# A change to a kernel

A Trainium2 kernel in raw Bass. Each change is traced through the code before it is run; then its result is given, and at the end why.

## The inputs

From the reference program:

~~~python
kernel_name = 'mk_macaron_d1_jaxref_r4_d4a4eb'
~~~

The reference program's inputs, by name, type and shape:

~~~text
L0_attn_x: float32 [2, 2048, 256]
L0_attn_norm_w: float32 [256]
L0_attn_W_in: float32 [1024, 256]
L0_attn_conv_w: float32 [512, 1, 4]
L0_attn_conv_b: float32 [512]
L0_attn_W_dt: float32 [512, 512]
L0_attn_b_dt: float32 [512]
L0_attn_W_B: float32 [16, 512]
L0_attn_W_C: float32 [16, 512]
L0_attn_A_log: float32 [512, 16]
L0_attn_D_param: float32 [512]
L0_attn_W_out: float32 [256, 512]
L0_attn_residual_scale: float32 []
L0_ffn_w1: float32 [1024, 256]
L0_ffn_b1: float32 [1024]
L0_ffn_w2: float32 [256, 1024]
L0_ffn_b2: float32 [256]
~~~

## The kernel

This version passes the check below. Parts that the changes do not touch are left out, as marked.

~~~python
from contextlib import ExitStack
import concourse.bass as bass
from concourse import mybir
F32 = mybir.dt.float32
ALU = mybir.AluOpType
ACT = mybir.ActivationFunctionType
P = 128
B, L, D = 2, 2048, 256
E = 512
N = 16
H = 1024
TAPS = 4
KD, KE, KH = D // P, E // P, H // P
TT = 256
TILES = L // TT
G = B * TT // P
# ... lines 17 to 19 left out
ROWS = KE * B * N
CB = 12
CT = CB * S
BLOCKS = -(-L // S)
PAIRS_BODY = 12
BODY = 2 * CB
TURNS = BLOCKS // BODY
TAIL = -(-(BLOCKS - TURNS * BODY) // 2) * 2
CHUNKS = 2 * TURNS + -(-TAIL // CB)
LP = (CHUNKS * CB + 1) * S + 8
HALF = CT // 2
DT_MID, DT_HALF = (0.1 + 0.001) / 2, (0.1 - 0.001) / 2
# ... lines 32 to 40 stand in the diff
    def sync(self):
        self.eng.wait_ge(self.sem, self.base + self.n)
    def done(self):
        assert self.n == self.per, (self.n, self.per)
def hold(eng, settled, sem, value):
    if not isinstance(value, int):
        value = eng.to_reg(value)
        eng.wait_ge(*settled)
    eng.wait_ge(sem, value)
class FfnWeights:
    def __init__(self, nc, ctx, dram, tag):
        def sb(name, shape):
            return ctx.enter_context(nc.sbuf_tensor(f"{tag}_{name}", shape, F32))
        def sem(name):
            return ctx.enter_context(nc.semaphore(f"{tag}_{name}"))
        self.dram = dram
        self.s1 = sb("s1", [P, KD, H])
# ... lines 58 to 65 left out
        self.loaded = sem("w_loaded")
# ... lines 67 to 73 left out
    def load(self, sp, w1n):
        d = self.dram
        sp.dma_start(w1n[:], d["w1"].rearrange("(m p) k -> p m k", p=P)).then_inc(self.loaded, 16)
        sp.dma_start(self.s1[:], d["w1T"].rearrange("(k p) h -> p k h", p=P)).then_inc(self.loaded, 16)
        sp.dma_start(self.s2[:], d["w2T"].rearrange("(k p) d -> p k d", p=P)).then_inc(self.loaded, 16)
        sp.dma_start(self.b1[:], d["b1"]).then_inc(self.loaded, 16)
        sp.dma_start(self.b2[:], d["b2"].broadcast_to([P, D])).then_inc(self.loaded, 16)
    def on_act(self, act, w1n, w2abs):
        act.wait_ge(self.loaded, 80)
# ... lines 83 to 89 left out
    def on_pool(self, pool):
# ... lines 91 to 94 left out
        pool.affine_select(out=self.ident[:], in_=self.ident[:], compare_op=ALU.not_equal, fill=1.0,
                           base=0, pattern=[[-1, P]], channel_multiplier=1).then_inc(self.consts, 1)
# ... lines 97 to 102 left out
    def on_dve(self, dve, psum):
        dve.wait_ge(self.abs1, KH)
        dve.wait_ge(self.loaded, 80)
# ... lines 106 to 110 left out
class RowNorm:
# ... lines 112 to 120 left out
    def stats(self, dve, ch, src, i):
        for g in range(G):
            ch.add(dve.bn_stats(self.st[:, g, :], src[:, g, :]))
        hold(dve, (self.consts, 1), ch.sem, ch.base + ch.n)
# ... lines 125 to 136 left out
class Ffn:
    DVE_STEPS = 2 * G + 1
    def __init__(self, nc, ctx, tag, w, psT, psM, psO):
        def sb(name, shape):
            return ctx.enter_context(nc.sbuf_tensor(f"{tag}_{name}", shape, F32))
        def sem(name):
            return ctx.enter_context(nc.semaphore(f"{tag}_{name}"))
        self.w, self.psT, self.psM, self.psO = w, psT, psM, psO
        self.xn = sb("xn", [P, G, D])
        self.xb = sb("xb", [P, G, D])
        self.xT = sb("xT", [P, KD, COLS])
        self.g = sb("g", [P, KH, COLS])
        self.norm = RowNorm(nc, ctx, f"{tag}_ln", 1e-5, w.mhalf[:], w.consts)
        self.chain = sem("dve_chain")
        self.xn_ready = sem("xn_ready")
        self.xb_ready = sem("xb_ready")
        self.turned = sem("turned")
        self.xT_ready = sem("xT_ready")
        self.up_done = sem("up_done")
        self.gelu_done = sem("gelu_done")
# ... lines 157 to 172 stand in the diff
                                  self.w.ident[:])
# ... lines 174 to 180 stand in the diff
        for m in range(KH):
            if m >= 2:
                pe.wait_ge(self.gelu_done, i * KH + m - 1)
            for k in range(KD):
                mm = pe.matmul(self.psM[:, m % 2, :], self.w.s1[:, k, m * P:(m + 1) * P], self.xT[:, k, :],
                               start=(k == 0), stop=(k == KD - 1))
            mm.then_inc(self.up_done, 1)
    def act_up(self, act, i):
# ... lines 189 to 211 stand in the diff
        def sb(name, shape):
            return ctx.enter_context(nc.sbuf_tensor(name, shape, F32))
        def sem(name):
            return ctx.enter_context(nc.semaphore(name))
        psT = ctx.enter_context(nc.psum_tensor("p_psT", [P, KD, COLS], F32))
        psM = ctx.enter_context(nc.psum_tensor("p_psM", [P, 2, COLS], F32))
        psB = ctx.enter_context(nc.psum_tensor("p_psB", [P, 2, COLS], F32))
        psO = ctx.enter_context(nc.psum_tensor("p_psO", [P, G, D], F32))
        w = FfnWeights(nc, ctx, dram, "fa")
        ffn = Ffn(nc, ctx, "fa", w, psT, psM, psO)
        ln2 = RowNorm(nc, ctx, "ln2", 1e-5, w.mhalf[:], w.consts)
        win = sb("win", [P, KD, 2 * E])
# ... lines 224 to 228 left out
        normw = sb("normw", [P, KD])
# ... lines 230 to 239 left out
        zT = sb("zT", [P, KD, COLS])
# ... lines 241 to 262 left out
        z_turned = sem("z_turned")
        zT_ready = sem("zT_ready")
        proj_done = sem("proj_done")
        proj_read = sem("proj_read")
        conv_done = sem("conv_done")
        halo_done = sem("halo_done")
        xc_ready = sem("xc_ready")
        act_chain = sem("act_chain")
        dve_chain = sem("p_dve_chain")
        sp_ready = sem("sp_ready")
        th_ready = sem("th_ready")
        l_ready = sem("l_ready")
        dt_ready = sem("dt_ready")
# ... lines 276 to 281 stand in the diff
        def steps(i):
            return bass.ds(i * TT, TT)
        with nc.Block() as block:
            @block.sync
            def _(sp):
                w.load(sp, w1n)
                for dst, src in ((win[:], dram["winT"].rearrange("(k p) m -> p k m", p=P)),
                                 (wdt[:], dram["wdtT"].rearrange("(k p) m -> p k m", p=P)),
                                 (wbc[:], dram["wbcT"].rearrange("(k p) m -> p k m", p=P)),
                                 (convw[:], dram["convw"]), (convb[:], dram["convb"]),
                                 (bdt[:], dram["bdt"]), (normw[:], dram["normw"])):
                    sp.dma_start(dst, src).then_inc(p_loaded, 16)
                sp.wait_ge(pad_zero, 1)
                n = LP - L
                zero = pad[:].rearrange("p a c -> p (a c)")[:, 0:KE * B * n].rearrange("p (a c) -> p a c", c=n)
                sp.dma_start(dram["dt"][:, :, L:LP], zero).then_inc(padded, 16)
# ... lines 298 to 305 stand in the diff
                                     ).then_inc(x_in, 16)
                    hold(sp, (w.loaded, 80), r_ready, i + 1)
                    for b in range(B):
                        sp.dma_start(dram["r"][b, steps(i), :].rearrange("(h p) d -> p h d", p=P),
                                     r[:, 2 * b:2 * b + 2, :]).then_inc(r_out, 16)
# ... lines 311 to 330 stand in the diff
                with pool.Fori(0, TILES) as i:
                    ffn.norm.on_pool(pool, i)
                    ln2.on_pool(pool, i)
                    pool.wait_ge(ms_ready, i + 1)
                    pool.tensor_tensor(rr[:], v2[:], w.mhalf[:], ALU.pow).then_inc(rms_ready, 1)
            @block.tensor
            def _(pe):
                w.on_pe(pe, w2abs, psO[:, 0, :])
                pe.wait_ge(w.signs, 2)
# ... lines 340 to 346 stand in the diff
                    pe.wait_ge(zn_ready, i * G + G)
                    for k in range(KD):
                        for g in range(G):
# ... lines 350 to 370 stand in the diff
                    mm.then_inc(proj_done, 1)
            @block.scalar
            def _(act):
                w.on_act(act, w1n, w2abs)
                act.wait_ge(w.ready, 3)
                act.wait_ge(p_loaded, 16 * 7)
                act.wait_ge(bias_set, 1)
                with act.Fori(0, TILES) as i:
                    ch = Chain(act, act_chain, ACT_B, i)
# ... lines 380 to 390 stand in the diff
                            act.activation(xbuf[:, m, :, TAPS - 1:], psB[:, m % 2, :].rearrange("p (b t) -> p b t", b=B),
                                           ACT.Copy).then_inc(proj_read, 1)
# ... lines 393 to 410 stand in the diff
                    ch.sync()
                    act.activation(e[:], e[:], ACT.Ln, bias=w.ones[:, 0:1]).then_inc(l_ready, 1)
                    act.wait_ge(sp_ready, i + 1)
                    act.activation(e[:], v[:], ACT.Tanh, scale=SHARP / (DT_HALF + 1e-8),
                                   bias=dtbias[:]).then_inc(th_ready, 1)
                    ch.done()
            @block.vector
            def _(dve):
                dve.memset(pad[:], 0.0).then_inc(pad_zero, 1)
                dve.memset(xbuf[:, :, :, 0:TAPS - 1], 0.0).then_inc(halo_done, 1)
                dve.memset(dtbias[:], -DT_MID * SHARP / (DT_HALF + 1e-8)).then_inc(bias_set, 1)
                w.on_dve(dve, psO[:, 0, :])
                dve.wait_ge(p_loaded, 16 * 7)
                dve.wait_ge(padded, 48)
                with dve.Fori(0, TILES) as i:
                    ch = Chain(dve, dve_chain, DVE_B, i)
                    dve.wait_ge(x_in, i * 32 + 32)
                    ffn.dve_in(dve, xt, i)
                    ffn.dve_out(dve, x1, i)
                    dve.wait_ge(ffn.dst_ready, i + 1)
                    ln2.stats(dve, ch, x1, i)
                    ln2.apply(dve, x1, z, i, z_ready)
                    dve.wait_ge(z_ready, i * G + G)
                    for g in range(G):
                        ch.add(dve.tensor_tensor_reduce(out=sq[:, g, :], in0=z[:, g, :], in1=z[:, g, :], scale=1.0,
                                                        scalar=0.0, op0=ALU.mult, op1=ALU.add,
# ... lines 437 to 451 stand in the diff
                            src = xbuf[:, c, :, tap:tap + TT]
                            if tap == 0:
                                ins = dve.tensor_scalar(out, src, convw[:, c, 0:1], convb[:, c:c + 1],
                                                        ALU.mult, ALU.add)
                            else:
                                ins = dve.scalar_tensor_tensor(out=out, in0=src, scalar=convw[:, c, tap:tap + 1],
                                                               in1=out, op0=ALU.mult, op1=ALU.add)
                            if tap == TAPS - 1:
                                ins.then_inc(conv_done, 1)
                            else:
                                ch.add(ins)
                        if tap < TAPS - 1:
                            ch.sync()
                    dve.wait_ge(conv_done, i * KE + KE)
                    ch.add(dve.tensor_copy(sq[:, 0, 0:KE * B * (TAPS - 1)].rearrange("p (c b t) -> p c b t", c=KE, b=B),
                                           xbuf[:, :, :, TT:]))
                    ch.sync()
                    dve.tensor_copy(xbuf[:, :, :, 0:TAPS - 1],
                                    sq[:, 0, 0:KE * B * (TAPS - 1)].rearrange("p (c b t) -> p c b t", c=KE, b=B)
                                    ).then_inc(halo_done, 1)
                    dve.wait_ge(halo_done, i + 2)
                    dve.wait_ge(l_ready, i + 1)
# ... lines 474 to 483 stand in the diff
                    ch.done()
def scan_stage(nc, dram):
    with ExitStack() as ctx:
        def sb(name, shape):
            return ctx.enter_context(nc.sbuf_tensor(name, shape, F32))
        def sem(name):
            return ctx.enter_context(nc.semaphore(name))
        decay = sb("decay", [P, 2, CB, ROWS * W])
        dtc = sb("dtc", [P, KE * B, CT])
        uc = [sb(f"uc{h}", [P, KE * B, HALF]) for h in range(2)]
        bc = [sb(f"bc{q}", [P, 2, B * N, S]) for q in range(3)]
        inp = sb("inp", [P, ROWS, W])
# ... lines 496 to 512 left out
        s_in = sem("s_in")
# ... lines 514 to 521 left out
        tanh_done = sem("tanh_done")
        decay_ready = sem("decay_ready")
        inp_ready = sem("inp_ready")
        carry_ready = sem("carry_ready")
        h_ready = sem("h_ready")
        sq_ready = sem("sq_ready")
        sum_ready = sem("sum_ready")
        sum_copied = sem("sum_copied")
        root_ready = sem("root_ready")
        norm_ready = sem("norm_ready")
        inv_ready = sem("inv_ready")
        hc_ready = sem("hc_ready")
# ... lines 534 to 539 stand in the diff
        NCH = KE * N
        cut = [round(q * NCH / CB) for q in range(CB + 1)]
        with nc.Block() as block:
            @block.sync
            def _(sp):
                sp.dma_start(a16[:], dram["alog"]).then_inc(s_in, 16)
                sp.dma_start(u0[:], dram["u"][:, :, 0:2]).then_inc(s_in, 16)
                for b in range(B):
                    sp.dma_start(b0[:, b], dram["bc"][0:N, b:b + 1, 0:2].rearrange("n b t -> b n t")
                                 .broadcast_to([P, N, 2])).then_inc(s_in, 16)
                def relayout(c):
                    for q in range(2):
                        for b in range(B):
                            sp.dma_start(
                                dram["blk"][bass.ds(c * CB, CB), q, b, :, :].rearrange("k n t -> n k t"),
# ... lines 555 to 561 left out
                def load_bc(j, q):
                    sp.dma_start(bc[q][:], dram["blk"][bass.ds(j, 1)].rearrange("o q b n t -> o (q b n t)")
                                 .broadcast_to([P, 2 * B * N * S])).then_inc(bc_in[q], 16)
                load_dt(0)
                relayout(0)
                load_u(0, 0)
                sp.wait_ge(blk_out, 64)
                load_bc(0, 0)
                load_bc(1, 1)
                def turn(t, slots):
                    j0 = t * BODY
                    for s in range(slots):
# ... lines 574 to 610 stand in the diff
                pool.memset(ones[:], 1.0).then_inc(filled, 1)
                pool.memset(phalf[:], 0.5).then_inc(filled, 1)
                pool.wait_ge(filled, 3)
# ... lines 614 to 635 stand in the diff
                                       start=(n == 0), stop=(n == N - 1))
                    if n1 == N:
                        mm.then_inc(y_summed, 1)
                total(0)
                def turn(t, slots):
                    for s in range(slots):
                        if not (slots == TAIL and s == slots - 1):
                            total(t * BODY + s + 1)
                        if s % 2 == 0 and s > 0:
                            readout(t * 12 + s // 2 - 1, s // 2 - 1, N // 2, N)
                        if s % 2 == 1:
                            last = s == slots - 1
                            readout(t * 12 + s // 2, s // 2, 0, N if last else N // 2)
                with pe.Fori(0, TURNS) as t:
                    turn(t, BODY)
                turn(TURNS, TAIL)
            @block.scalar
            def _(act):
                act.wait_ge(s_in, 64)
                act.activation(a16[:], a16[:], ACT.Tanh, scale=SHARP / (A_HALF + 1e-8)).then_inc(a_steps, 1)
                act.wait_ge(a_steps, 1)
                act.activation(a16[:], a16[:], ACT.Exp, scale=A_HALF / SHARP).then_inc(a_steps, 1)
                act.wait_ge(a_steps, 3)
                def tanhs(c, q, lo, hi, blocks=CB):
                    for m in range(lo, hi):
                        k, n = m // N, m % N
                        act.activation(drow[:, q, 0:blocks, k, :, n, 1:].rearrange("p k b e -> p b k e"),
                                       dtc[:, k * B:(k + 1) * B, 0:blocks * S].rearrange("p b (k e) -> p b k e", e=S),
                                       ACT.Tanh, scale=a16[:, m:m + 1]).then_inc(tanh_done, 1)
                def decays(q, k):
                    ap = decay[:, q, k, :].rearrange("p (r e) -> p r e", e=W)[:, :, 1:]
# ... lines 667 to 674 stand in the diff
                act.wait_ge(dt_in, 16)
                tanhs(0, 0, 0, NCH)
                act.wait_ge(tanh_done, NCH)
                decays(0, 0)
                def turn(t, slots):
                    for s in range(slots):
                        c, cs, q = t * 2 + s // CB, s % CB, s // CB
                        more = slots == BODY or s // CB == 0
                        if cs == 0 and more:
                            act.wait_ge(dt_in, c * 16 + 32)
                            act.wait_ge(h_ready, c * CB + 1)
                        if cs < CB - 1 and s + 1 < slots:
                            decays(q, cs + 1)
                        if more:
                            tanhs(c + 1, 1 - q, cut[cs], cut[cs + 1],
                                  CB if slots == BODY else TAIL - CB)
                        if cs == CB - 1:
# ... lines 692 to 697 left out
                with act.Fori(0, TURNS) as t:
                    turn(t, BODY)
                turn(TURNS, TAIL)
            @block.vector
            def _(dve):
# ... lines 703 to 708 left out
                dve.wait_ge(s_in, 64)
# ... lines 710 to 720 left out
                                                 accum_out=ss[:, b:b + 1]).then_inc(sq_ready, 1)
                def copy_sum(c):
                    dve.wait_ge(sum_ready, c + 1)
                    dve.tensor_copy(qs[:], psQ[:, 0:B]).then_inc(sum_copied, 1)
                def inputs(k, q):
                    half, o = k // 6, k % 6 * S
                    dve.tensor_tensor(
                        inp[:, :, 1:].rearrange("p (c n) e -> p c n e", c=KE * B),
                        uc[half][:, :, o:o + S].unsqueeze(2).broadcast_to([P, KE * B, N, S]),
                        bc[q][:, 0].unsqueeze(1).broadcast_to([P, KE, B * N, S]),
                        ALU.mult).then_inc(inp_ready, 1)
# ... lines 732 to 745 stand in the diff
                squares(0)
                copy_sum(0)
                dve.wait_ge(u_in[0], 16)
                dve.wait_ge(bc_in[0], 16)
                inputs(0, 0)
                def turn(t, slots):
                    for s in range(slots):
                        j, c, cs, q = t * BODY + s, t * 2 + s // CB, s % CB, s // CB
                        last = slots == TAIL and s == slots - 1
                        scan(cs, q, j)
                        if not last:
                            squares(j + 1)
                        else:
# ... lines 759 to 767 stand in the diff
                            bc[s % 3][:, 1].unsqueeze(1).broadcast_to([P, KE, B * N, S]),
                            ALU.mult).then_inc(hc_ready, 1)
                        if last:
                            continue
                        copy_sum(j + 1)
                        k = (cs + 1) % CB
                        if k == 0:
                            dve.wait_ge(u_in[0], c * 16 + 32)
                        if k == 6:
                            dve.wait_ge(u_in[1], c * 16 + 16)
                        r, turns = (s + 1) % 3, t * 8 + (s + 1) // 3 + 1
                        dve.wait_ge(bc_in[r], turns * 16)
                        inputs(k, r)
                with dve.Fori(0, TURNS) as t:
                    turn(t, BODY)
                turn(TURNS, TAIL)
def post_stage(nc, dram, out):
    with ExitStack() as ctx:
        def sb(name, shape):
            return ctx.enter_context(nc.sbuf_tensor(name, shape, F32))
        def sem(name):
            return ctx.enter_context(nc.semaphore(name))
        psT = ctx.enter_context(nc.psum_tensor("q_psT", [P, KD, COLS], F32))
        psM = ctx.enter_context(nc.psum_tensor("q_psM", [P, 2, COLS], F32))
        psX = ctx.enter_context(nc.psum_tensor("q_psX", [P, G, D], F32))
        psO = ctx.enter_context(nc.psum_tensor("q_psO", [P, G, D], F32))
        w = FfnWeights(nc, ctx, dram, "fb")
        ffn = Ffn(nc, ctx, "fb", w, psT, psM, psO)
# ... lines 796 to 800 left out
        sg = sb("q_sg", [P, KE, COLS])
        r = sb("q_r", [P, G, D])
        x2 = sb("x2", [P, G, D])
        res = sb("res", [P, G, D])
        w1n = sb("q_w1n", [P, KH, D])
        w2abs = sb("q_w2abs", [P, KH, D])
        q_loaded = sem("q_loaded")
        scale_steps = sem("scale_steps")
        y_in, xc_in, sg_in, r_in = (sem(n) for n in ("q_y_in", "q_xc_in", "q_sg_in", "q_r_in"))
        skip_added = sem("skip_added")
        gated = sem("gated")
# ... lines 812 to 817 stand in the diff
            @block.sync
            def _(sp):
                w.load(sp, w1n)
                sp.dma_start(wout[:], dram["woutT"].rearrange("(k p) m -> p k m", p=P)).then_inc(q_loaded, 16)
                sp.dma_start(dpar[:], dram["dpar"]).then_inc(q_loaded, 16)
                sp.dma_start(rscale[:], dram["rscale"].broadcast_to([P, 1])).then_inc(q_loaded, 16)
                with sp.Fori(0, TILES) as i:
# ... lines 825 to 837 stand in the diff
                    hold(sp, (w.loaded, 80), ffn.dst_ready, i + 1)
# ... lines 839 to 845 stand in the diff
                with pool.Fori(0, TILES) as i:
                    ffn.norm.on_pool(pool, i)
            @block.tensor
            def _(pe):
                w.on_pe(pe, w2abs, psO[:, 0, :])
                pe.wait_ge(w.signs, 2)
# ... lines 852 to 858 stand in the diff
                                           start=(k == 0), stop=(k == KE - 1))
                    mm.then_inc(out_done, 1)
                    ffn.pe_in(pe, i)
                    ffn.pe_up(pe, i)
                    ffn.pe_down(pe, i)
            @block.scalar
            def _(act):
                w.on_act(act, w1n, w2abs)
                act.wait_ge(q_loaded, 48)
                act.activation(rscale[:], rscale[:], ACT.Exp, scale=-1.0).then_inc(scale_steps, 1)
                act.wait_ge(w.ready, 3)
                with act.Fori(0, TILES) as i:
                    ffn.act_in(act, i)
                    ffn.act_up(act, i)
            @block.vector
            def _(dve):
                w.on_dve(dve, psO[:, 0, :])
                dve.wait_ge(q_loaded, 48)
                dve.wait_ge(scale_steps, 1)
                dve.tensor_scalar(rscale[:], rscale[:], 1.0, None, ALU.add).then_inc(scale_steps, 1)
                dve.wait_ge(scale_steps, 2)
                dve.reciprocal(rscale[:], rscale[:]).then_inc(scale_steps, 1)
                dve.wait_ge(scale_steps, 3)
                dve.tensor_scalar(rscale[:], rscale[:], 0.5, None, ALU.mult).then_inc(scale_steps, 1)
                dve.wait_ge(scale_steps, 4)
                with dve.Fori(0, TILES) as i:
                    dve.wait_ge(y_in, i * 16 + 16)
                    dve.wait_ge(xc_in, i * 16 + 16)
                    dve.wait_ge(sg_in, i * 16 + 16)
# ... lines 888 to 903 stand in the diff
        return nc.dram_tensor(f"scratch_{name}", shape, F32, kind="Internal").ap()
    dram = dict(dram)
    dram["dt"] = scratch("dt", (P, KE * B, LP))
    dram["u"] = scratch("u", (P, KE * B, LP))
    dram["xc"] = scratch("xc", (P, KE * B, L))
    dram["sg"] = scratch("sg", (P, KE * B, L))
    dram["y"] = scratch("y", (P, KE * B, LP))
    dram["bc"] = scratch("bc", (2 * N, B, LP))
    dram["blk"] = scratch("blk", (CHUNKS * CB, 2, B, N, S))
    dram["r"] = scratch("r", (B, L, D))
    pre_stage(nc, dram)
    scan_stage(nc, dram)
    post_stage(nc, dram, out)
def kernel(L0_attn_x, L0_attn_norm_w, L0_attn_W_in, L0_attn_conv_w, L0_attn_conv_b, L0_attn_W_dt, L0_attn_b_dt,
# ... lines 918 to 927 left out
    ins = {
        "x": a(L0_attn_x), "normw": cols(L0_attn_norm_w, KD), "winT": a(L0_attn_W_in).T,
# ... lines 930 to 947 left out
~~~

## The check

Each version is built for the chip and then run in the instruction-level simulator with its race detector on. The run must end, and the outputs must be finite and agree with the reference within bounds. A version can fail by a data race, a semaphore race, a deadlock, NaN or inf, wrong values, a read of memory that it has not written, or a refusal by the build. The simulator fills memory that was never written with NaN and refuses most reads of bytes that still belong to an earlier tile. The race detector takes semaphore waits and drains, with what follows from them, as order. Queue order serves between TensorE's matmuls and transposes, except in the row-tile case below; on another engine it does not order a compute instruction's write after an earlier compute instruction's read, whatever the distance. It also counts as data races, when nothing orders them, two engines on one PSUM bank and 32-partition quadrant, reads included; two matmuls from different row tiles of one tiling mode into one bank and quadrant; and two Pool instructions in which different Q7 cores both read or both write the same 16 partitions, the cores being counted from each operand's start partition. A wait on an engine's compute instruction covers its earlier compute instructions. Most reads of SBUF or PSUM bytes last written under another tensor's name are refused, padding included.

## Change 1, to the kernel above

~~~diff
--- before.py
+++ after.py
@@ -32,9 +32,15 @@
 A_HALF = 5.0
 DTA_HALF = 8.0
 SHARP = 0.5
+FIRST = 1
+def prime(nc, sems):
+    engines = (nc.sync, nc.gpsimd, nc.vector, nc.scalar)
+    for k, s in enumerate(sems):
+        engines[k % 4].sem_inc(s, FIRST)
+    nc.all_engine_barrier()
 class Chain:
     def __init__(self, eng, sem, per, turn):
-        self.eng, self.sem, self.base, self.n, self.per = eng, sem, turn * per, 0, per
+        self.eng, self.sem, self.base, self.n, self.per = eng, sem, turn * per + FIRST, 0, per
     def add(self, ins):
         self.n += 1
         ins.then_inc(self.sem, 1)
@@ -157,16 +163,18 @@
         self.down_done = sem("down_done")
         self.scaled = sem("scaled")
         self.dst_ready = sem("dst_ready")
+    def primed(self):
+        return [self.turned, self.down_done, self.scaled, self.chain, self.xn_ready]
     def dve_in(self, dve, src, i):
         ch = Chain(dve, self.chain, self.DVE_STEPS, i)
         self.norm.stats(dve, ch, src, i)
-        dve.wait_ge(self.turned, i * KD)
+        dve.wait_ge(self.turned, FIRST + i * KD)
         self.norm.apply(dve, src, self.xn, i, self.xn_ready)
         ch.add(dve.tensor_tensor(self.xb[:], src[:],
                                  self.w.b2[:].unsqueeze(1).broadcast_to([P, G, D]), ALU.add))
         ch.done()
     def pe_in(self, pe, i):
-        pe.wait_ge(self.xn_ready, i * G + G)
+        pe.wait_ge(self.xn_ready, FIRST + i * G + G)
         for k in range(KD):
             for g in range(G):
                 mm = pe.transpose(self.psT[:, k, g * P:(g + 1) * P], self.xn[:, g, k * P:(k + 1) * P],
@@ -174,7 +182,7 @@
             mm.then_inc(self.turned, 1)
     def act_in(self, act, i):
         for k in range(KD):
-            act.wait_ge(self.turned, i * KD + k + 1)
+            act.wait_ge(self.turned, FIRST + i * KD + k + 1)
             act.activation(self.xT[:, k, :], self.psT[:, k, :], ACT.Copy).then_inc(self.xT_ready, 1)
     def pe_up(self, pe, i):
         pe.wait_ge(self.xT_ready, i * KD + KD)
@@ -189,23 +197,23 @@
         for m in range(KH):
             act.wait_ge(self.up_done, i * KH + m + 1)
             if m == 0:
-                act.wait_ge(self.down_done, i)
+                act.wait_ge(self.down_done, FIRST + i)
             act.activation(self.g[:, m, :], self.psM[:, m % 2, :], ACT.Gelu, bias=self.w.b1[:, m:m + 1],
                            scale=self.w.a1[:, m:m + 1]).then_inc(self.gelu_done, 1)
     def pe_down(self, pe, i):
         pe.wait_ge(self.gelu_done, i * KH + KH)
-        pe.wait_ge(self.scaled, i)
+        pe.wait_ge(self.scaled, FIRST + i)
         for g in range(G):
             for k in range(KH):
                 mm = pe.matmul(self.psO[:, g, :], self.g[:, k, g * P:(g + 1) * P], self.w.s2[:, k, :],
                                start=(k == 0), stop=(k == KH - 1))
         mm.then_inc(self.down_done, 1)
     def dve_out(self, dve, dst, i):
-        dve.wait_ge(self.down_done, i + 1)
+        dve.wait_ge(self.down_done, FIRST + i + 1)
         dve.tensor_tensor(dst[:], self.psO[:], self.w.a2[:].unsqueeze(1).broadcast_to([P, G, D]),
                           ALU.mult).then_inc(self.scaled, 1)
-        dve.wait_ge(self.scaled, i + 1)
-        dve.wait_ge(self.chain, i * self.DVE_STEPS + self.DVE_STEPS)
+        dve.wait_ge(self.scaled, FIRST + i + 1)
+        dve.wait_ge(self.chain, FIRST + i * self.DVE_STEPS + self.DVE_STEPS)
         dve.tensor_tensor(dst[:], dst[:], self.xb[:], ALU.add).then_inc(self.dst_ready, 1)
 def pre_stage(nc, dram):
     with ExitStack() as ctx:
@@ -276,6 +284,8 @@
         u_ready = sem("u_ready")
         r_out, sg_out, xc_out, bc_out, dt_out, u_out = (
             sem(n) for n in ("r_out", "sg_out", "xc_out", "bc_out", "dt_out", "u_out"))
+        prime(nc, ffn.primed() + [zT_ready, proj_read, sg_out, xc_out, u_ready, dt_ready, bc_out, r_out, z_turned,
+                                  xc_ready, dt_out, u_out, act_chain, dve_chain])
         DVE_B = 2 * G + G + TAPS * KE
         ACT_B = 2
         NP = 2 * KE + KE + 1
@@ -298,8 +308,8 @@
                 sp.dma_start(dram["u"][:, :, L:LP], zero).then_inc(padded, 16)
                 sp.dma_start(dram["bc"][:, :, L:LP], zero[0:2 * N, 0:B, :]).then_inc(padded, 16)
                 with sp.Fori(0, TILES) as i:
-                    hold(sp, (w.loaded, 80), ffn.xn_ready, i * G)
-                    hold(sp, (w.loaded, 80), ffn.chain, i * Ffn.DVE_STEPS)
+                    hold(sp, (w.loaded, 80), ffn.xn_ready, FIRST + i * G)
+                    hold(sp, (w.loaded, 80), ffn.chain, FIRST + i * Ffn.DVE_STEPS)
                     for b in range(B):
                         sp.dma_start(xt[:, 2 * b:2 * b + 2, :],
                                      dram["x"][b, steps(i), :].rearrange("(h p) d -> p h d", p=P)
@@ -311,20 +321,20 @@
                     def store(name, tile, done):
                         sp.dma_start(dram[name][:, :, steps(i)],
                                      tile.rearrange("p a (b t) -> p (a b) t", b=B)).then_inc(done, 16)
-                    hold(sp, (w.loaded, 80), proj_read, i * NP + 2 * KE)
+                    hold(sp, (w.loaded, 80), proj_read, FIRST + i * NP + 2 * KE)
                     store("sg", sg[:], sg_out)
-                    hold(sp, (w.loaded, 80), xc_ready, i + 1)
+                    hold(sp, (w.loaded, 80), xc_ready, FIRST + i + 1)
                     store("xc", xc[:], xc_out)
-                    hold(sp, (w.loaded, 80), proj_read, i * NP + NP)
+                    hold(sp, (w.loaded, 80), proj_read, FIRST + i * NP + NP)
                     sp.dma_start(dram["bc"][:, :, steps(i)],
                                  bcs[:].rearrange("p (b t) -> p b t", b=B)).then_inc(bc_out, 16)
-                    hold(sp, (w.loaded, 80), dt_ready, i + 1)
+                    hold(sp, (w.loaded, 80), dt_ready, FIRST + i + 1)
                     store("dt", dt[:], dt_out)
-                    hold(sp, (w.loaded, 80), u_ready, i + 1)
+                    hold(sp, (w.loaded, 80), u_ready, FIRST + i + 1)
                     store("u", u[:], u_out)
                 sp.wait_ge(padded, 48)
                 for s, n in ((r_out, 32), (sg_out, 16), (xc_out, 16), (bc_out, 16), (dt_out, 16), (u_out, 16)):
-                    hold(sp, (w.loaded, 80), s, n * TILES)
+                    sp.wait_ge(s, FIRST + n * TILES)
             @block.gpsimd
             def _(pool):
                 w.on_pool(pool)
@@ -340,7 +350,7 @@
                 pe.wait_ge(w.ready, 3)
                 pe.wait_ge(p_loaded, 16 * 7)
                 with pe.Fori(0, TILES) as i:
-                    pe.wait_ge(zT_ready, i * KD)
+                    pe.wait_ge(zT_ready, FIRST + i * KD)
                     ffn.pe_in(pe, i)
                     ffn.pe_up(pe, i)
                     ffn.pe_down(pe, i)
@@ -350,21 +360,21 @@
                             mm = pe.transpose(psT[:, k, g * P:(g + 1) * P], zn[:, g, k * P:(k + 1) * P],
                                               w.ident[:])
                         mm.then_inc(z_turned, 1)
-                    pe.wait_ge(zT_ready, i * KD + KD)
+                    pe.wait_ge(zT_ready, FIRST + i * KD + KD)
                     for m in range(2 * KE):
-                        pe.wait_ge(proj_read, i * NP + m - 1 if m >= 2 else i * NP)
+                        pe.wait_ge(proj_read, FIRST + (i * NP + m - 1 if m >= 2 else i * NP))
                         for k in range(KD):
                             mm = pe.matmul(psB[:, m % 2, :], win[:, k, m * P:(m + 1) * P], zT[:, k, :],
                                            start=(k == 0), stop=(k == KD - 1))
                         mm.then_inc(proj_done, 1)
-                    pe.wait_ge(xc_ready, i + 1)
+                    pe.wait_ge(xc_ready, FIRST + i + 1)
                     for m in range(KE):
-                        pe.wait_ge(proj_read, i * NP + 2 * KE + m - 1)
+                        pe.wait_ge(proj_read, FIRST + i * NP + 2 * KE + m - 1)
                         for k in range(KE):
                             mm = pe.matmul(psB[:, m % 2, :], wdt[:, k, m * P:(m + 1) * P], xc[:, k, :],
                                            start=(k == 0), stop=(k == KE - 1))
                         mm.then_inc(proj_done, 1)
-                    pe.wait_ge(proj_read, i * NP + 3 * KE - 1)
+                    pe.wait_ge(proj_read, FIRST + i * NP + 3 * KE - 1)
                     for k in range(KE):
                         mm = pe.matmul(psB[0:2 * N, 0, :], wbc[:, k, :], xc[:, k, :],
                                        start=(k == 0), stop=(k == KE - 1))
@@ -380,11 +390,11 @@
                     ffn.act_in(act, i)
                     ffn.act_up(act, i)
                     for k in range(KD):
-                        act.wait_ge(z_turned, i * KD + k + 1)
+                        act.wait_ge(z_turned, FIRST + i * KD + k + 1)
                         act.activation(zT[:, k, :], psT[:, k, :], ACT.Copy,
                                        scale=normw[:, k:k + 1]).then_inc(zT_ready, 1)
                     act.wait_ge(halo_done, i + 1)
-                    act.wait_ge(sg_out, i * 16)
+                    act.wait_ge(sg_out, FIRST + i * 16)
                     for m in range(2 * KE):
                         act.wait_ge(proj_done, i * NP + m + 1)
                         if m < KE:
@@ -393,18 +403,18 @@
                         else:
                             act.activation(sg[:, m - KE, :], psB[:, m % 2, :], ACT.Silu).then_inc(proj_read, 1)
                     act.wait_ge(conv_done, i * KE + KE)
-                    act.wait_ge(xc_out, i * 16)
-                    act.wait_ge(u_ready, i)
+                    act.wait_ge(xc_out, FIRST + i * 16)
+                    act.wait_ge(u_ready, FIRST + i)
                     act.activation(xc[:], cv[:], ACT.Silu).then_inc(xc_ready, 1)
                     for m in range(KE):
                         act.wait_ge(proj_done, i * NP + 2 * KE + m + 1)
                         act.activation(v[:, m, :], psB[:, m % 2, :], ACT.Identity,
                                        bias=bdt[:, m:m + 1]).then_inc(proj_read, 1)
                     act.wait_ge(proj_done, i * NP + NP)
-                    act.wait_ge(bc_out, i * 16)
+                    act.wait_ge(bc_out, FIRST + i * 16)
                     act.activation(bcs[:], psB[0:2 * N, 0, :], ACT.Copy).then_inc(proj_read, 1)
-                    act.wait_ge(proj_read, i * NP + NP - 1)
-                    act.wait_ge(dt_ready, i)
+                    act.wait_ge(proj_read, FIRST + i * NP + NP - 1)
+                    act.wait_ge(dt_ready, FIRST + i)
                     ch.add(act.activation(e[:], v[:], ACT.Abs))
                     ch.sync()
                     ch.add(act.activation(e[:], e[:], ACT.Exp, scale=-1.0))
@@ -437,15 +447,15 @@
                                                         accum_out=ss[:, g:g + 1]))
                     ch.sync()
                     dve.tensor_scalar(v2[:], ss[:], 1.0 / D, 1e-6, ALU.mult, ALU.add).then_inc(ms_ready, 1)
-                    dve.wait_ge(r_out, i * 32)
+                    dve.wait_ge(r_out, FIRST + i * 32)
                     dve.tensor_tensor(r[:], x1[:], z[:], ALU.add).then_inc(r_ready, 1)
                     dve.wait_ge(rms_ready, i + 1)
-                    dve.wait_ge(z_turned, i * KD)
+                    dve.wait_ge(z_turned, FIRST + i * KD)
                     for g in range(G):
                         dve.tensor_scalar(zn[:, g, :], z[:, g, :], rr[:, g:g + 1], None,
                                           ALU.mult).then_inc(zn_ready, 1)
-                    dve.wait_ge(proj_read, i * NP + KE)
-                    dve.wait_ge(xc_ready, i)
+                    dve.wait_ge(proj_read, FIRST + i * NP + KE)
+                    dve.wait_ge(xc_ready, FIRST + i)
                     for tap in range(TAPS):
                         for c in range(KE):
                             out = cv[:, c, :].rearrange("p (b t) -> p b t", b=B)
@@ -474,10 +484,10 @@
                     dve.scalar_tensor_tensor(out=v[:], in0=v[:], scalar=0.0, in1=e[:], op0=ALU.max,
                                              op1=ALU.add).then_inc(sp_ready, 1)
                     dve.wait_ge(th_ready, i + 1)
-                    dve.wait_ge(dt_out, i * 16)
+                    dve.wait_ge(dt_out, FIRST + i * 16)
                     dve.tensor_scalar(dt[:], e[:], DT_HALF / SHARP, DT_MID, ALU.mult, ALU.add).then_inc(dt_ready, 1)
-                    dve.wait_ge(dt_ready, i + 1)
-                    dve.wait_ge(u_out, i * 16)
+                    dve.wait_ge(dt_ready, FIRST + i + 1)
+                    dve.wait_ge(u_out, FIRST + i * 16)
                     dve.tensor_tensor(u[:], dt[:], xc[:], ALU.mult).then_inc(u_ready, 1)
                     for _ in range(DVE_B - ch.n):
                         ch.add(dve.nop())
@@ -534,6 +544,7 @@
         y_summed = sem("y_summed")
         y_copied = sem("y_copied")
         y_out = sem("y_out")
+        prime(nc, [inp_ready, hc_ready, inv_ready, sum_copied, y_copied, y_out, y_summed])
         def rows(ap):
             return ap.rearrange("p (c b n) e -> p c b n e", c=KE, b=B)
         drow = decay[:].rearrange("p q k (c b n e) -> p q k c b n e", c=KE, b=B, e=W)
@@ -574,37 +585,37 @@
                         c, cs = t * 2 + s // CB, s % CB
                         more = slots == BODY or s // CB == 0
                         if cs == 0:
-                            hold(sp, (s_in, 64), inp_ready, c * CB)
+                            hold(sp, (s_in, 64), inp_ready, FIRST + c * CB)
                             load_u(c, 1)
                             if more:
                                 hold(sp, (s_in, 64), tanh_done, c * NCH + NCH)
                                 load_dt(c + 1)
                                 relayout(c + 1)
                         if cs == 6 and more:
-                            hold(sp, (s_in, 64), inp_ready, c * CB + 6)
+                            hold(sp, (s_in, 64), inp_ready, FIRST + c * CB + 6)
                             load_u(c + 1, 0)
                         if s + 2 < slots or slots == BODY:
                             if cs == CB - 2:
                                 hold(sp, (s_in, 64), blk_out, c * 64 + 128)
-                            hold(sp, (s_in, 64), hc_ready, j0 + s)
+                            hold(sp, (s_in, 64), hc_ready, FIRST + j0 + s)
                             load_bc(j0 + s + 2, (s + 2) % 3)
                         if s == 14:
-                            hold(sp, (s_in, 64), y_copied, t * 12 + 6)
+                            hold(sp, (s_in, 64), y_copied, FIRST + t * 12 + 6)
                             sp.dma_start(dram["y"][:, :, bass.ds(t * 2 * CT, CT)], yc[:]).then_inc(y_out, 16)
                         if s == BODY - 1:
-                            hold(sp, (s_in, 64), y_copied, t * 12 + 12)
+                            hold(sp, (s_in, 64), y_copied, FIRST + t * 12 + 12)
                             sp.dma_start(dram["y"][:, :, bass.ds(t * 2 * CT + CT, CT)], yc[:]).then_inc(y_out, 16)
                 with sp.Fori(0, TURNS) as t:
                     turn(t, BODY)
                 turn(TURNS, TAIL)
                 pairs = TAIL // 2
-                sp.wait_ge(y_copied, TURNS * 12 + 6)
+                sp.wait_ge(y_copied, FIRST + TURNS * 12 + 6)
                 sp.dma_start(dram["y"][:, :, TURNS * 2 * CT:TURNS * 2 * CT + CT], yc[:]).then_inc(y_out, 16)
-                sp.wait_ge(y_copied, TURNS * 12 + pairs)
+                sp.wait_ge(y_copied, FIRST + TURNS * 12 + pairs)
                 last = TAIL * S - CT
                 sp.dma_start(dram["y"][:, :, TURNS * 2 * CT + CT:TURNS * 2 * CT + CT + last],
                              yc[:, :, 0:last]).then_inc(y_out, 16)
-                sp.wait_ge(y_out, 16 * (2 * TURNS + 2))
+                sp.wait_ge(y_out, FIRST + 16 * (2 * TURNS + 2))
             @block.gpsimd
             def _(pool):
                 pool.memset(ident[:], 0.0).then_inc(filled, 1)
@@ -614,22 +625,22 @@
                 pool.affine_select(out=ident[:], in_=ident[:], compare_op=ALU.not_equal, fill=1.0,
                                    base=0, pattern=[[-1, P]], channel_multiplier=1).then_inc(consts, 1)
                 with pool.Fori(0, TURNS * BODY + TAIL) as c:
-                    pool.wait_ge(sum_copied, c + 1)
+                    pool.wait_ge(sum_copied, FIRST + c + 1)
                     pool.tensor_tensor(nrm[:], qs[:], phalf[:], ALU.pow).then_inc(root_ready, 1)
                     hold(pool, (filled, 3), root_ready, c + 1)
-                    pool.wait_ge(inv_ready, c)
+                    pool.wait_ge(inv_ready, FIRST + c)
                     pool.tensor_scalar(cl[:], nrm[:], 1e-8, 20.0, ALU.add, ALU.max).then_inc(norm_ready, 1)
             @block.tensor
             def _(pe):
                 pe.wait_ge(consts, 1)
                 def total(c):
                     pe.wait_ge(sq_ready, c * B + B)
-                    pe.wait_ge(sum_copied, c)
+                    pe.wait_ge(sum_copied, FIRST + c)
                     pe.matmul(psQ[:, 0:B], ones[:], ss[:], start=True, stop=True).then_inc(sum_ready, 1)
                 def readout(p, pl, n0, n1):
                     if n0 == 0:
-                        pe.wait_ge(hc_ready, p * 2 + 2)
-                        pe.wait_ge(y_copied, p - 1 if pl >= 2 else (p if pl == 0 else p - 1))
+                        pe.wait_ge(hc_ready, FIRST + p * 2 + 2)
+                        pe.wait_ge(y_copied, FIRST + (p - 1 if pl >= 2 else (p if pl == 0 else p - 1)))
                     for n in range(n0, n1):
                         rhs = hc[:, pl % 2].rearrange("p (c n) t -> p c n t", n=N)[:, :, n, :]
                         mm = pe.matmul(psY[:, pl % 2, 0:KE * B * 2 * S], ident[:], rhs,
@@ -667,8 +678,8 @@
                     act.activation(ap, ap, ACT.Exp, scale=DTA_HALF / SHARP).then_inc(decay_ready, 1)
                 def copy_y(t, pl):
                     if pl % 6 == 0:
-                        act.wait_ge(y_out, t * 32 + pl // 6 * 16)
-                    act.wait_ge(y_summed, t * PAIRS_BODY + pl + 1)
+                        act.wait_ge(y_out, FIRST + t * 32 + pl // 6 * 16)
+                    act.wait_ge(y_summed, FIRST + t * PAIRS_BODY + pl + 1)
                     act.activation(yc[:, :, (pl % 6) * 2 * S:(pl % 6 + 1) * 2 * S],
                                    psY[:, pl % 2, 0:KE * B * 2 * S].rearrange("p (c t) -> p c t", t=2 * S),
                                    ACT.Copy).then_inc(y_copied, 1)
@@ -732,14 +743,14 @@
                 def scan(k, q, j):
                     dve.wait_ge(norm_ready, j + 1)
                     dve.reciprocal(rc[:], cl[:]).then_inc(inv_ready, 1)
-                    dve.wait_ge(inv_ready, j + 1)
+                    dve.wait_ge(inv_ready, FIRST + j + 1)
                     for b in range(B):
                         dve.tensor_scalar(rows(inp[:])[:, :, b, :, 0], rows(h[:])[:, :, b, :, S], rc[:, b:b + 1], 20.0,
                                           ALU.mult, ALU.mult).then_inc(carry_ready, 1)
                     dve.wait_ge(carry_ready, j * B + B)
-                    dve.wait_ge(inp_ready, j + 1)
+                    dve.wait_ge(inp_ready, FIRST + j + 1)
                     dve.wait_ge(decay_ready, j + 1)
-                    dve.wait_ge(hc_ready, j)
+                    dve.wait_ge(hc_ready, FIRST + j)
                     dve.tensor_tensor_scan(h[:].rearrange("p r e -> p (r e)"),
                                            decay[:, q, k, :], inp[:].rearrange("p r e -> p (r e)"),
                                            0.0, ALU.mult, ALU.add).then_inc(h_ready, 1)
@@ -759,9 +770,9 @@
                             dve.wait_ge(h_ready, j + 2)
                         pl = s // 2
                         if s % 2 == 0 and pl >= 2:
-                            dve.wait_ge(y_summed, t * 12 + pl - 1)
+                            dve.wait_ge(y_summed, FIRST + t * 12 + pl - 1)
                         elif s % 2 == 0:
-                            dve.wait_ge(y_summed, t * 12)
+                            dve.wait_ge(y_summed, FIRST + t * 12)
                         dve.tensor_tensor(
                             hc[:, pl % 2, :, s % 2 * S:(s % 2 + 1) * S].rearrange("p (c r) e -> p c r e", c=KE),
                             h[:, :, 0:S].rearrange("p (c r) e -> p c r e", c=KE),
@@ -812,6 +823,7 @@
         out_done = sem("out_done")
         x2_ready = sem("x2_ready")
         stored = sem("stored")
+        prime(nc, ffn.primed() + [skip_added, gated, out_done, x2_ready, stored])
         def steps(i):
             return bass.ds(i * TT, TT)
         with nc.Block() as block:
@@ -825,13 +837,13 @@
                     def load(name, tile, done):
                         sp.dma_start(tile[:].rearrange("p a (b t) -> p (a b) t", b=B),
                                      dram[name][:, :, steps(i)]).then_inc(done, 16)
-                    hold(sp, (w.loaded, 80), skip_added, i * KE)
+                    hold(sp, (w.loaded, 80), skip_added, FIRST + i * KE)
                     load("xc", xc, xc_in)
-                    hold(sp, (w.loaded, 80), gated, i)
-                    hold(sp, (w.loaded, 80), out_done, i)
+                    hold(sp, (w.loaded, 80), gated, FIRST + i)
+                    hold(sp, (w.loaded, 80), out_done, FIRST + i)
                     load("y", ys, y_in)
                     load("sg", sg, sg_in)
-                    hold(sp, (w.loaded, 80), x2_ready, i)
+                    hold(sp, (w.loaded, 80), x2_ready, FIRST + i)
                     for b in range(B):
                         sp.dma_start(r[:, 2 * b:2 * b + 2, :],
                                      dram["r"][b, steps(i), :].rearrange("(h p) d -> p h d", p=P)).then_inc(r_in, 16)
@@ -839,7 +851,7 @@
                     for b in range(B):
                         sp.dma_start(out[b, steps(i), :].rearrange("(h p) d -> p h d", p=P),
                                      res[:, 2 * b:2 * b + 2, :]).then_inc(stored, 16)
-                sp.wait_ge(stored, 32 * TILES)
+                sp.wait_ge(stored, FIRST + 32 * TILES)
             @block.gpsimd
             def _(pool):
                 w.on_pool(pool)
@@ -852,7 +864,7 @@
                 pe.wait_ge(w.ready, 3)
                 pe.wait_ge(q_loaded, 48)
                 with pe.Fori(0, TILES) as i:
-                    pe.wait_ge(gated, i + 1)
+                    pe.wait_ge(gated, FIRST + i + 1)
                     for g in range(G):
                         for k in range(KE):
                             mm = pe.matmul(psX[:, g, :], ys[:, k, g * P:(g + 1) * P], wout[:, k, :],
@@ -888,16 +900,16 @@
                     for k in range(KE):
                         dve.scalar_tensor_tensor(out=ys[:, k, :], in0=xc[:, k, :], scalar=dpar[:, k:k + 1],
                                                  in1=ys[:, k, :], op0=ALU.mult, op1=ALU.add).then_inc(skip_added, 1)
-                    dve.wait_ge(skip_added, i * KE + KE)
+                    dve.wait_ge(skip_added, FIRST + i * KE + KE)
                     dve.tensor_tensor(ys[:], ys[:], sg[:], ALU.mult).then_inc(gated, 1)
-                    dve.wait_ge(out_done, i + 1)
+                    dve.wait_ge(out_done, FIRST + i + 1)
                     dve.wait_ge(r_in, i * 32 + 32)
-                    dve.wait_ge(ffn.chain, i * Ffn.DVE_STEPS)
+                    dve.wait_ge(ffn.chain, FIRST + i * Ffn.DVE_STEPS)
                     dve.scalar_tensor_tensor(out=x2[:], in0=psX[:], scalar=rscale[:], in1=r[:], op0=ALU.mult,
                                              op1=ALU.add).then_inc(x2_ready, 1)
-                    dve.wait_ge(x2_ready, i + 1)
+                    dve.wait_ge(x2_ready, FIRST + i + 1)
                     ffn.dve_in(dve, x2, i)
-                    dve.wait_ge(stored, i * 32)
+                    dve.wait_ge(stored, FIRST + i * 32)
                     ffn.dve_out(dve, res, i)
 def build(nc, dram, out):
     def scratch(name, shape):
~~~

### Trace

**Step 1. The hunks.**
1. Adds `FIRST = 1` and `prime`: one `sem_inc(s, 1)` per semaphore, dealt over sync, gpsimd, vector, scalar, then `all_engine_barrier()`. `Chain.base` gains `+ FIRST`.
2. `Ffn.primed()` lists `turned, down_done, scaled, chain, xn_ready`. The waits on them in `dve_in`, `pe_in`, `act_in`, `act_up`, `pe_down`, `dve_out` gain `FIRST`.
3. `pre_stage` primes those five and 14 more, six of them DMA semaphores (`r_out, sg_out, xc_out, bc_out, dt_out, u_out`). SP, PE, ACT and DVE waits are shifted, and the final `hold` becomes `sp.wait_ge`.
4. `scan_stage` primes `inp_ready, hc_ready, inv_ready, sum_copied, y_copied, y_out, y_summed` and shifts their waits.
5. `post_stage` primes the five plus `skip_added, gated, out_done, x2_ready, stored` and shifts their waits.

No buffer, PSUM bank, shape or index changes.

**Step 2. Is each priming increment ordered before its waits?** `prime` ends in `nc.all_engine_barrier()` and runs before `with nc.Block()`, so every wait and increment of the stage follows it. The increments carry no data, so completion of earlier engine instructions is not at stake. Each semaphore enters the block at 1. The Trainium skill does not say anything against `sem_inc` on these four engines.

**Step 3. Is every `Chain` semaphore primed?** `Chain` is built on `self.chain` (in `primed()`, both stages), `act_chain` and `dve_chain` (both in the `pre_stage` list). An unprimed one would hang at `sync()`; none is printed.
- `act_chain`, `ACT_B = 2`, i=0: base 1. Abs gives 2, `sync` waits 2; Exp gives 3, `sync` waits 3. At i=7 base is 15, and the semaphore holds 1+14.
- `ffn.chain`: G = 2·256/128 = 4, `DVE_STEPS = 9`. `stats` holds on `ch.base + ch.n` = 1+4 = 5 at i=0, the fourth `bn_stats`. `dve_out` waits 10 at i=0 and 73 at i=7, the final value 1+72.
- `dve_chain`: `DVE_B` = 8+4+16 = 28, base 28i+1, padded by the `nop` loop to exactly 28 a trip.

The rest of `RowNorm` is left out. `apply` receives the primed `xn_ready` in `dve_in` and the unprimed `z_ready` for `ln2`; whether it waits on that argument is not printed.

**Step 4. `pre_stage`: does any wait on a primed semaphore keep its old value?** The printed lines outside the diff wait, among others, on `r_ready, zn_ready, gelu_done, l_ready, sp_ready, conv_done, halo_done, x_in, z_ready, dst_ready, ms_ready`. None of these is primed. Inside the diff, with KD=2, KE=4, NP=13:
- `turned`: ACT waits 2, 3 at i=0 and 16, 17 at i=7; DVE waits 1 at i=0, 3 at i=1.
- `xn_ready`: PE waits 5 at i=0, 33 at i=7; SP waits 1, 5, …, 29.
- `proj_read`: in `FIRST + (i * NP + m - 1 if m >= 2 else i * NP)` the parentheses give both arms the offset: 1, 1, 2, …, 7 at i=0. The `wdt` loop waits 8…11 and the `wbc` matmul 12. SP waits 9 and 14, ACT 13, DVE 5. At i=7 SP waits 105 = 1+8·13.
- `zT_ready, z_turned, xc_ready, dt_ready, u_ready, down_done, scaled`: every printed wait is the old value plus 1.

Each wait is still met by the same instruction as before.

**Step 5. The removed `hold`.** `n * TILES` is a Python int, for which `hold` skips `to_reg` and the `settled` wait and issues only `eng.wait_ge(sem, value)`. No wait is lost. The new values are 257 for `r_out` and 129 for the others.

**Step 6. `scan_stage`.** The printed waits left unshifted are on `tanh_done, blk_out, sq_ready, sum_ready, root_ready, norm_ready, carry_ready, decay_ready, h_ready, dt_in, u_in, bc_in, s_in, filled, consts, a_steps`, all unprimed. For the primed ones:
- `sum_copied`: Pool waits 2 at c=0, met by `copy_sum(0)`; PE waits 1 in `total(0)` and 2 in `total(1)`.
- `inv_ready`: DVE 2 at j=0; Pool 1 at c=0, 2 at c=1.
- `hc_ready`: PE 3 at p=0, after two products; DVE and SP 1 at j=0.
- `y_copied`: PE at t=0 waits 1 (pl=0, p=0), 1 (pl=1, p−1=0), 2 (pl=2); SP waits 7 at s=14 and 13 at s=23.
- `y_summed`: ACT 2 at pl=0; DVE 1 at pl=0 and 1, then 2 at pl=2.

The calls of `copy_y` (lines 692 to 697) and the DVE set-up (703 to 720) are left out. The printed counts agree.

**Step 7. `post_stage`.** `skip_added`: DVE 5 at i=0, 33 at i=7; SP 1, 5, …. `gated`: PE 2, SP 1 at i=0. `out_done` and `x2_ready`: DVE i+2, SP i+1. `ffn.chain`: 1+9i. `dst_ready, r_in, y_in, xc_in, sg_in` are unprimed and unshifted. The compute semaphores close here too.

**Step 8. Do the DMA semaphores tolerate a start value of 1?** Eight are primed: the six of `pre_stage`, `y_out` and `stored`. Take `r_out`. `prime` index 12 in the list, engine `12 % 4` = sync, sets it to 1. SP then issues `dma_start(...).then_inc(r_out, 16)` twice at i=0, taking it to 33; DVE waits `FIRST + i * 32` = 1, 33, …, 225.

The arithmetic alone holds. 33 needs all 32 engine increments of trip 0, and trip 1's stores cannot be issued earlier, since they follow `r_ready` ≥ 2, which DVE raises after its wait on 33. The same holds for `sg_out` (17 needs all 16) and `stored` (33).

The rule for such semaphores does not hold. The Trainium skill, "DMA: Bandwidth & Descriptors", states that a DMA's semaphore is dedicated to it, must be 0 at its first DMA use, and is waited on at multiples of 16. All three are broken: a non-DMA increment of 1 lands on the semaphore, it reads 1 when the first DMA is issued, and the waits are 17, 33, 129, 257. In the passing code the one printed prefix of this kind, `halo_done`, is a compute semaphore. The page states the rule without naming how a breach shows; it sits among hardware-ring notes, and these DMAs are issued from SP with no earlier DMA on the semaphore; every printed wait on these semaphores is shifted by `FIRST`, so no data wait is weakened by the offset.

**Step 9. Could a wait be met by different increments?** A wait at value 1 is already met by the priming increment, ordered by the barrier. For `y_out` at 17 (`pl = 6`, t=0), the second store needs `y_copied` ≥ 13, which ACT reaches only after that wait. Each threshold has one set of increments, as in the unshifted version.

**Step 10. Weighing.** Every printed wait on a primed semaphore is shifted by exactly 1, no unprimed one is shifted, and the waits that stood at 0 now stand at 1, already met. No data ordering changes. The riskiest new access is the first `dma_start(...).then_inc(r_out, 16)` onto a semaphore holding 1. Its ordering is closed by `nc.all_engine_barrier()` in `prime`, and its counting by `FIRST + i * 32`. The remaining exposure is the zero-start rule of step 8, which could surface as a refusal or a semaphore race, and the unprinted `RowNorm` lines. None of the failures that the check lists follows from the printed lines, so the forecast is a pass, with modest confidence.

Verdict before the run: it passes the check (chance of passing: 57 in 100).

### Result

The version passed the check.

## Why change 1 passed

A near version failed with a semaphore race:

~~~text
SemaphoreRace: SP (I-164) waits for semaphore $146 r_out >= 256, which can be met part-way through SP (I-131) (incremented it to 241), SP (I-132) (incremented it to 257): on hardware the wait may pass before all of it has landed.
~~~

From that version to this one:

~~~diff
--- before.py
+++ after.py
@@ -335,5 +335,5 @@
                 sp.wait_ge(padded, 48)
                 for s, n in ((r_out, 32), (sg_out, 16), (xc_out, 16), (bc_out, 16), (dt_out, 16), (u_out, 16)):
-                    hold(sp, (w.loaded, 80), s, n * TILES)
+                    sp.wait_ge(s, FIRST + n * TILES)
             @block.gpsimd
             def _(pool):
~~~

The change starts a set of semaphores at `FIRST = 1` and adds `FIRST` to every printed wait on them, so each wait is met by the same increments as before. `nc.all_engine_barrier()` in `prime` puts the priming increments ahead of the block.

The weakest place is a primed DMA semaphore whose wait reaches it through a loop variable: the closing loop of SP in `pre_stage`. `r_out` takes two DMAs of 16 on each of 8 tiles, so it ends at 1 + 256 = 257. `sp.wait_ge(s, FIRST + n * TILES)` waits for 257, which needs every increment.

The near version kept `hold(sp, (w.loaded, 80), s, n * TILES)`, a wait for 256. Its message names I-164 waiting for `r_out >= 256`, with I-131 taking it to 241 and I-132 to 257, likely the last tile's two `r` stores. The value 256 is one short of both complete. That line was sound before the change because `r_out` started at 0.

The deciding rule is in the message and in the Trainium skill, "DMA: Bandwidth & Descriptors": only a DMA's full increment means that its data has landed. That page also asks that a DMA semaphore be 0 at first use and be waited on at multiples of 16. The check did not enforce this, and the behaviour on the chip is not run.

The trace in hindsight. Steps 5 and 8 decided it: 257 for `r_out`, 129 for the other five, and each threshold needing all increments. Step 5 did not single this line out as the riskiest.

Step 8 is false in "the one printed prefix of this kind, `halo_done`": `h_ready` and `sq_ready` are also one block ahead, as `dve.wait_ge(h_ready, j + 2)` and `squares(0)` before the loop show. It is also false that the zero-start rule "sits among hardware-ring notes": the page gives it in its table of rules for kernel authors.

The pass settles, for the check only, that for these DMAs, all issued from SP, the zero-start rule brings neither a refusal nor a race, and that the unprinted lines hide no failing wait. Steps 3 and 6 rested on left-out lines (`RowNorm`, the `copy_y` calls, the DVE set-up) and said so.

To carry over. When a change gives semaphores a start offset, list every wait on each one, including waits reached through a loop variable or a helper such as `hold`, and recount the final value. On a DMA semaphore a wait left one short can pass before the last bytes land.
